# A change to a kernel

A Trainium2 kernel in Tile for eight cores. Each change is traced through the code before it is run; then its result is given, and at the end why.

## The inputs

From the reference program:

~~~python
kernel_name = 'mk_adaln_d1_jaxref_r4_8ba7d6'
~~~

The reference program's inputs, by name, type and shape, before any split over the cores:

~~~text
L0_attn_x: bfloat16 [1, 4096, 256]
L0_attn_Wq: bfloat16 [256, 256]
L0_attn_Wk: bfloat16 [256, 256]
L0_attn_Wv: bfloat16 [256, 256]
L0_attn_Wo: bfloat16 [256, 256]
L0_ffn_ln_scale: bfloat16 [256]
L0_ffn_ln_bias: bfloat16 [256]
L0_ffn_attn_w: bfloat16 [256, 256]
L0_ffn_attn_b: bfloat16 [256]
L0_ffn_gate_w: bfloat16 [8, 256]
L0_ffn_w1: bfloat16 [8, 256, 1024]
L0_ffn_b1: bfloat16 [8, 1024]
L0_ffn_w2: bfloat16 [8, 1024, 256]
L0_ffn_b2: bfloat16 [8, 256]
L0_ffn_next_w: bfloat16 [256, 256]
L0_ffn_next_b: bfloat16 [256]
L0_c: bfloat16 [1, 256]
L0_wmod: bfloat16 [256, 1536]
~~~

## The kernel

This version passes the check below.

~~~python
import numpy as np
import ml_dtypes
import concourse.bass as bass
from concourse import mybir
FP32 = mybir.dt.float32
BF16 = mybir.dt.bfloat16
ALU = mybir.AluOpType
ACT = mybir.ActivationFunctionType
ENG = mybir.EngineType
SHIFT = 45.0
SCALE = 0.25
S, D, H, HD = 4096, 256, 16, 16
def input_shard_spec():
    return {}
def _consts():
    bf = ml_dtypes.bfloat16
    inv = 1.0 / 10000.0 ** (np.arange(0, HD, 2, dtype=np.float64) / HD)
    ang = np.arange(S, dtype=np.float64)[:, None] * inv[None, :]
    cos = np.repeat(np.cos(ang), 2, axis=1).T
    sin = np.repeat(np.sin(ang), 2, axis=1).T
    ktab = np.tile(np.concatenate([cos, sin], 0), (4, 1)).astype(np.float32)
    qtab = np.zeros((8, 128, 2, 512), np.float32)
    for i in range(8):
        qtab[i, :, 0] = np.tile(cos[:, i::8], (8, 1))
        qtab[i, :, 1] = np.tile(sin[:, i::8], (8, 1))
    ident = np.eye(128, dtype=np.float32)
    pk = np.zeros((128, 256), np.float32)
    qa = np.zeros((128, 256), np.float32)
    qb = np.zeros((128, 256), np.float32)
    for g2 in range(2):
        for g in range(4):
            base = g2 * 64 + g * 16
            col = g2 * 128 + g * 32
            for d in range(16):
                pk[base + d, col + d] = 1
                pk[base + d, col + 16 + d] = 1
                qa[base + d, col + d] = 1
                qb[base + d, col + 16 + d] = 1
                if d % 2 == 0:
                    qb[base + d + 1, col + d] = -1
                    qa[base + d + 1, col + 16 + d] = 1
                else:
                    qb[base + d - 1, col + d] = 1
                    qa[base + d - 1, col + 16 + d] = -1
    perm = np.concatenate([pk, qa, qb, ident], 1).astype(bf)
    mA = np.zeros((8, 128, 128), np.float32)
    mI = np.zeros((128, 16), np.float32)
    p = np.arange(128)
    for g in range(4):
        mI[32 * g : 32 * g + 16] = np.eye(16)
        for i in range(8):
            for jj in range(16):
                mA[i, 32 * g + jj] = np.where(p > 8 * jj + i, -1e30, 0.0)
    ei = np.zeros((128, 2, 128), np.float32)
    for t2 in range(2):
        for e4 in range(4):
            ei[t2 * 4 + e4, t2, e4 * 32 : e4 * 32 + 32] = 1
    return ktab, qtab, perm, mA.astype(bf), mI.astype(bf), ei.astype(bf), ident
def _pack(segs):
    units, cur, room = [], [], 512
    for kt, lo, hi in segs:
        while lo < hi:
            n = min(room, hi - lo)
            cur.append((kt, lo, lo + n))
            lo += n
            room -= n
            if room == 0:
                units.append(cur)
                cur, room = [], 512
    if cur:
        units.append(cur)
    return units
UNITS_A = _pack([(kt, 16 * kt, 512) for kt in range(32)])
UNITS_B = _pack(
    [(kt, 16 * kt, 384) for kt in range(24)] + [(kt, max(384, 16 * kt), 512) for kt in range(32)]
)
def kernel(tc, ins, outs):
    nc = tc.nc
    out = outs[0]
    x = ins["L0_attn_x"][0]
    ktab, qtab, perm, mA, mI, ei, identf = _consts()
    ktab_d = nc.inline_tensor(ktab, name="ktab_c")
    qtab_d = nc.inline_tensor(qtab, name="qtab_c")
    perm_d = nc.inline_tensor(perm, name="perm_c")
    mA_d = nc.inline_tensor(mA, name="mask_a_c")
    mI_d = nc.inline_tensor(mI, name="mask_i_c")
    ei_d = nc.inline_tensor(ei, name="ei_c")
    idf_d = nc.inline_tensor(identf, name="identf_c")
    pid = nc.sync.partition_id()
    with (
        tc.sbuf_pool(name="const", bufs=1) as cp,
        tc.sbuf_pool(name="work", bufs=2) as wp,
        tc.sbuf_pool(name="pbuf", bufs=5) as pp,
        tc.psum_pool(name="ps_s", bufs=2) as ps_s,
        tc.psum_pool(name="ps_o", bufs=1) as ps_o,
        tc.psum_pool(name="ps_m", bufs=2) as ps_m,
        tc.manual_schedule(engines={ENG.PE, ENG.Activation, ENG.DVE}),
    ):
        early_cm = tc.sbuf_pool(name="early", bufs=1)
        ep = early_cm.__enter__()
        def psm(dt=FP32):
            return ps_m.tile([128, 512 if dt == FP32 else 1024], dt, name="m", tag="m")
        perm_t = cp.tile([128, 896], BF16, name="perm_t")
        ident = perm_t[:, 768:896]
        cT = cp.tile([128, 2], BF16, name="cT")
        wk_n = ep.tile([128, 2, 256], BF16, name="wk_n", tag="wkn")
        wq_n = ep.tile([128, 2, 256], BF16, name="wq_n", tag="wqn")
        wv_n = ep.tile([128, 2, 256], BF16, name="wv_n", tag="wvn")
        wmod = ep.tile([128, 2, 1536], BF16, name="wmod")
        x_own = cp.tile([128, 4, 256], BF16, name="x_own")
        xc = [None] * 8
        ct = [None] * 8
        qt_t = ep.tile([128, 2, 512], FP32, name="qt_t")
        mA_t = cp.tile([128, 128], BF16, name="mA_t")
        mI_t = cp.tile([128, 16], BF16, name="mI_t")
        ei_t = cp.tile([128, 2, 128], BF16, name="ei_t")
        idf = cp.tile([128, 128], FP32, name="idf")
        w1 = cp.tile([128, 8, 2, 1024], BF16, name="w1")
        b1p = cp.tile([128, 1024], BF16, name="b1p")
        b2p = cp.tile([128, 256], BF16, name="b2p")
        nbp = cp.tile([128, 256], BF16, name="nbp")
        one0 = cp.tile([128, 128], BF16, name="one0")
        lnsc = cp.tile([128, 2], BF16, name="lnsc")
        lnbi = cp.tile([128, 2], BF16, name="lnbi")
        attb = cp.tile([128, 2], BF16, name="attb")
        def ldw(t, name, eng):
            eng.dma_start(out=t[:], in_=ins[name].rearrange("(k p) d -> p k d", p=128))
        def ldx(c, eng=nc.sync):
            xc[c] = ep.tile([128, 4, 256], BF16, name=f"x{c}", tag="x", bufs=3)
            eng.dma_start(out=xc[c][:], in_=x[512 * c : 512 * c + 512, :].rearrange("(t p) d -> p t d", p=128))
        def ldct(c):
            ct[c] = ep.tile([128, 512], FP32, name=f"ct{c}", tag="ct", bufs=2)
            nc.sync.dma_start(out=ct[c][:], in_=ktab_d[:, 512 * c : 512 * c + 512])
        wm = ins["L0_wmod"].rearrange("(k p) d -> p k d", p=128)
        nc.sync.dma_start(
            out=x_own[:],
            in_=x.rearrange("(t p i) d -> i p t d", i=8, p=128)[bass.ds(pid, 1)].rearrange("i p t d -> p (i t) d"),
        )
        ldx(0, nc.scalar)
        ldw(wk_n, "L0_attn_Wk", nc.scalar)
        nc.sync.dma_start(out=perm_t[:], in_=perm_d[:, :])
        ldw(wq_n, "L0_attn_Wq", nc.scalar)
        nc.scalar.dma_start(out=cT[:], in_=ins["L0_c"][0, :].rearrange("(k p) -> p k", p=128))
        nc.scalar.dma_start(out=wmod[:, :, 0:512], in_=wm[:, :, 0:512])
        ldct(0)
        nc.sync.dma_start(out=qt_t[:], in_=qtab_d[bass.ds(pid, 1)].rearrange("i p a n -> p (i a) n"))
        ldw(wv_n, "L0_attn_Wv", nc.sync)
        nc.sync.dma_start(out=mA_t[:], in_=mA_d[bass.ds(pid, 1)].rearrange("i p n -> p (i n)"))
        nc.sync.dma_start(out=mI_t[:], in_=mI_d[:, :])
        ldx(1)
        ldct(1)
        ldx(2)
        def late_loads():
            nc.sync.dma_start(out=wmod[:, :, 512:1536], in_=wm[:, :, 512:1536])
            nc.sync.dma_start(out=idf[:], in_=idf_d[:, :])
            nc.sync.dma_start(out=ei_t[:], in_=ei_d[:, :, :])
            nc.sync.dma_start(out=b1p[0:8, :], in_=ins["L0_ffn_b1"][:, :])
            nc.sync.dma_start(out=b2p[0:8, :], in_=ins["L0_ffn_b2"][:, :])
            nc.sync.dma_start(out=nbp[0:1, :], in_=ins["L0_ffn_next_b"].rearrange("(o d) -> o d", o=1))
            for t, n in ((lnsc, "L0_ffn_ln_scale"), (lnbi, "L0_ffn_ln_bias"), (attb, "L0_ffn_attn_b")):
                nc.sync.dma_start(out=t[:], in_=ins[n].rearrange("(k p) -> p k", p=128))
        def load_w1():
            for e in range(8):
                nc.sync.dma_start(out=w1[:, e], in_=ins["L0_ffn_w1"][e].rearrange("(k p) h -> p k h", p=128))
        nhalf = cp.tile([128, 8], FP32, name="nhalf")
        nc.gpsimd.memset(nhalf[:], -0.5)
        zer = cp.tile([128, 128], BF16, name="zer")
        nc.gpsimd.memset(zer[:], 0.0)
        c32 = cp.tile([128, 2], FP32, name="c32")
        ex = cp.tile([128, 2], FP32, name="ex")
        sc = cp.tile([128, 2], BF16, name="sc")
        nc.gpsimd.tensor_copy(out=c32[:], in_=cT[:])
        nc.scalar.activation(out=ex[:], in_=c32[:], func=ACT.Exp, scale=-1.0)
        modc = cp.tile([128, 4], FP32, name="modc")
        def silu():
            nc.vector.tensor_scalar(out=ex[:], in0=ex[:], scalar1=1.0, scalar2=None, op0=ALU.add)
            nc.vector.reciprocal(out=ex[:], in_=ex[:])
            nc.vector.tensor_mul(sc[:], c32[:], ex[:])
        def mod_cols():
            mps = psm()
            for m in range(4):
                for k in range(2):
                    nc.tensor.matmul(
                        mps[:, m : m + 1], lhsT=wmod[:, k, 128 * m : 128 * m + 128], rhs=sc[:, k : k + 1],
                        start=(k == 0), stop=(k == 1),
                    )
            nc.scalar.copy(out=modc[:, 0:2], in_=mps[:, 0:2])
            nc.scalar.activation(out=modc[:, 2:4], in_=mps[:, 2:4], func=ACT.Identity, bias=1.0)
        WK = ep.tile([128, 2, 512], BF16, name="WK")
        WQA = ep.tile([128, 2, 512], BF16, name="WQA")
        WQB = ep.tile([128, 2, 512], BF16, name="WQB")
        WV = ep.tile([128, 2, 256], BF16, name="WV")
        def wprep(dst, src, po, n, banks):
            for dk in range(2):
                for hf in range(2):
                    nc.tensor.matmul(
                        banks[dk][:, hf * n : hf * n + n], lhsT=src[:, hf, 128 * dk : 128 * dk + 128],
                        rhs=perm_t[:, po : po + n], start=True, stop=True,
                    )
            for dk in range(2):
                nc.scalar.copy(out=dst[:, dk, :], in_=banks[dk][:, 0 : 2 * n])
        def sbanks():
            sp = ps_s.tile([128, 2, 512], FP32, name="sp", tag="sp")
            return [sp[:, 0, :], sp[:, 1, :]]
        def rstd(mv, nt, name, pool):
            ve = pool.tile([128, nt], FP32, name="ve_" + name, tag=f"ve{nt}")
            rs = pool.tile([128, nt], FP32, name="rs_" + name, tag=f"rs{nt}")
            nc.vector.tensor_scalar(out=ve[:], in0=mv[:, :, 1], scalar1=1e-5, scalar2=None, op0=ALU.add)
            nc.gpsimd.tensor_tensor(out=rs[:], in0=ve[:], in1=nhalf[:, 0:nt], op=ALU.pow)
            return rs
        Z = {}
        def normed(src, name, key):
            st = wp.tile([128, 4, 6], FP32, name="st_" + name, tag="st4")
            mv = wp.tile([128, 4, 2], FP32, name="mv_" + name, tag="mv4")
            for t in range(2):
                nc.vector.bn_stats(out=st[:, t, :], in_=src[:, t, :])
            yield
            for t in range(2, 4):
                nc.vector.bn_stats(out=st[:, t, :], in_=src[:, t, :])
            for t in range(4):
                nc.vector.bn_aggr(out=mv[:, t, :], in_=st[:, t, :])
            rs = rstd(mv, 4, name, wp)
            yield
            z = ep.tile([128, 4, 256], BF16, name="z_" + name, tag="z4", bufs=3)
            Z[key] = z
            for t in range(4):
                nc.vector.tensor_scalar(
                    out=z[:, t, :], in0=src[:, t, :], scalar1=mv[:, t, 0:1], scalar2=rs[:, t : t + 1],
                    op0=ALU.subtract, op1=ALU.mult,
                )
                if t % 2:
                    yield
        def step(g):
            if g is not None:
                next(g, None)
        hT = [ep.tile([128, 2, 512], BF16, name=f"hT{c}", tag=f"hT{c}") for c in range(8)]
        hTo = ep.tile([128, 2, 512], BF16, name="hTo")
        def transp(z, dst, act=False):
            ps = psm(BF16)
            for dk in range(2):
                for t in range(4):
                    nc.tensor.transpose(
                        ps[:, dk * 512 + t * 128 : dk * 512 + t * 128 + 128], z[:, t, 128 * dk : 128 * dk + 128], ident
                    )
            for dk in range(2):
                if act:
                    nc.scalar.activation(
                        out=dst[:, dk, :], in_=ps[:, dk * 512 : dk * 512 + 512], func=ACT.Identity,
                        scale=modc[:, 2 + dk : 3 + dk], bias=modc[:, dk : dk + 1],
                    )
                else:
                    nc.vector.tensor_scalar(
                        out=dst[:, dk, :], in0=ps[:, dk * 512 : dk * 512 + 512],
                        scalar1=modc[:, 2 + dk : 3 + dk], scalar2=modc[:, dk : dk + 1], op0=ALU.mult, op1=ALU.add,
                    )
        KT = [[cp.tile([128, 512], BF16, name=f"KT{G}_{c}", tag=f"KT{G}_{c}") for c in range(8)] for G in range(4)]
        QT = [cp.tile([128, 512], BF16, name=f"QT{G}", tag=f"QT{G}") for G in range(4)]
        VA = [cp.tile([128, 4, 16, 17], BF16, name=f"VA{c}", tag=f"VA{c}") for c in range(8)]
        def kproj(G, c):
            ps = psm()
            for dk in range(2):
                nc.tensor.matmul(
                    ps[:], lhsT=WK[:, dk, 128 * G : 128 * G + 128], rhs=hT[c][:, dk, :], start=(dk == 0), stop=(dk == 1)
                )
            nc.vector.tensor_tensor(out=KT[G][c][:], in0=ps[:], in1=ct[c][:], op=ALU.mult)
        def vproj(c, half):
            ps = psm()
            for tt in range(2):
                t = half * 2 + tt
                for dk in range(2):
                    nc.tensor.matmul(
                        ps[:, tt * 256 : tt * 256 + 256], lhsT=hT[c][:, dk, 128 * t : 128 * t + 128], rhs=WV[:, dk, :],
                        start=(dk == 0), stop=(dk == 1),
                    )
            nc.vector.tensor_copy(
                out=VA[c][:, 2 * half : 2 * half + 2, :, 0:16],
                in_=ps[:].rearrange("p (t h d) -> p t h d", t=2, h=16),
            )
        def qproj(G):
            pa, pb = psm(), psm()
            for w, ps in ((WQA, pa), (WQB, pb)):
                for dk in range(2):
                    nc.tensor.matmul(
                        ps[:], lhsT=w[:, dk, 128 * G : 128 * G + 128], rhs=hTo[:, dk, :], start=(dk == 0), stop=(dk == 1)
                    )
            ta = ep.tile([128, 512], FP32, name="ta", tag="ta")
            tb = ep.tile([128, 512], FP32, name="tb", tag="tb")
            nc.vector.tensor_tensor(out=ta[:], in0=pa[:], in1=qt_t[:, 0, :], op=ALU.mult)
            nc.vector.tensor_tensor(out=tb[:], in0=pb[:], in1=qt_t[:, 1, :], op=ALU.mult)
            nc.vector.tensor_tensor(out=QT[G][:], in0=ta[:], in1=tb[:], op=ALU.add)
        nc.gpsimd.memset(VA[0][:, :, :, 16:17], 1.0)
        n0, no = normed(xc[0], "x0", 0), normed(x_own, "own", "own")
        wprep(WQA, wq_n, 256, 256, sbanks())
        ob0 = [ps_o.tile([128, 512], FP32, name=f"wt{k}", tag=f"ot{k}") for k in range(2)]
        wprep(WQB, wq_n, 512, 256, ob0)
        step(no)
        step(no)
        step(n0)
        silu()
        step(no)
        step(no)
        step(n0)
        mod_cols()
        transp(Z["own"], hTo, act=True)
        wprep(WK, wk_n, 0, 256, sbanks())
        step(n0)
        step(n0)
        transp(Z[0], hT[0])
        qproj(0)
        kproj(0, 0)
        wprep(WV, wv_n, 768, 128, sbanks())
        kproj(1, 0)
        qproj(1)
        n1 = normed(xc[1], "x1", 1)
        step(n1)
        step(n1)
        for t in (b1p, b2p, nbp, one0):
            nc.gpsimd.memset(t[:], 0.0)
        nc.gpsimd.memset(one0[0:1, :], 1.0)
        for c in range(1, 8):
            nc.gpsimd.memset(VA[c][:, :, :, 16:17], 1.0)
        late_loads()
        GA = cp.tile([128, 256], FP32, name="GA")
        SB = cp.tile([128, 256], FP32, name="SB")
        CB1 = cp.tile([128, 256], FP32, name="CB1")
        GB = cp.tile([128, 256], FP32, name="GB")
        WOP = cp.tile([128, 2, 256], BF16, name="WOP")
        WA = cp.tile([128, 2, 256], BF16, name="WA")
        WN = cp.tile([128, 2, 256], BF16, name="WN")
        def bg_mod():
            scb = ep.tile([128, 2, 128], BF16, name="scb")
            nc.vector.tensor_copy(out=scb[:], in_=sc[:].unsqueeze(2).to_broadcast([128, 2, 128]))
            tmp = ep.tile([128, 2, 256], FP32, name="gtmp")
            for i, (d0, d1) in enumerate(((GA, SB), (CB1, GB))):
                ps = psm()
                for k in range(2):
                    nc.tensor.matmul(
                        ps[:], lhsT=scb[:, k, :], rhs=wmod[:, k, 512 + 512 * i : 1024 + 512 * i],
                        start=(k == 0), stop=(k == 1),
                    )
                for j, d in enumerate((d0, d1)):
                    src = ps[:, 256 * j : 256 * j + 256]
                    if d is SB:
                        nc.vector.tensor_copy(out=d[:], in_=src)
                    elif d is CB1:
                        nc.vector.tensor_scalar(out=d[:], in0=src, scalar1=1.0, scalar2=None, op0=ALU.add)
                    else:
                        nc.vector.tensor_scalar(
                            out=tmp[:, 0, :], in0=src, scalar1=0.0, scalar2=2.0, op0=ALU.is_ge, op1=ALU.mult
                        )
                        nc.vector.tensor_scalar(
                            out=tmp[:, 1, :], in0=src, scalar1=-1.0, scalar2=None, op0=ALU.mult
                        )
                        nc.vector.tensor_tensor(out=tmp[:, 1, :], in0=tmp[:, 1, :], in1=src, op=ALU.max)
                        nc.vector.tensor_scalar(
                            out=tmp[:, 1, :], in0=tmp[:, 1, :], scalar1=0.25, scalar2=None, op0=ALU.max
                        )
                        nc.vector.scalar_tensor_tensor(
                            out=d[:], in0=tmp[:, 0, :], scalar=-1.0, in1=tmp[:, 1, :], op0=ALU.add, op1=ALU.mult
                        )
                yield
        def bg_wt(dst, src, gain):
            ps = psm(BF16)
            for k in range(2):
                for hf in range(2):
                    nc.tensor.transpose(
                        ps[:, k * 256 + hf * 128 : k * 256 + hf * 128 + 128], src[:, hf, 128 * k : 128 * k + 128], ident
                    )
            for k in range(2):
                if gain is None:
                    nc.vector.tensor_copy(out=dst[:, k, :], in_=ps[:, 256 * k : 256 * k + 256])
                else:
                    nc.vector.tensor_tensor(out=dst[:, k, :], in0=ps[:, 256 * k : 256 * k + 256], in1=gain[:], op=ALU.mult)
            yield
        def bg_chunk(c, nx):
            transp(Z[c], hT[c])
            step(nx)
            yield
            kproj(0, c)
            step(nx)
            yield
            vproj(c, 0)
            step(nx)
            yield
            vproj(c, 1)
            step(nx)
            yield
            kproj(1, c)
            yield
        def bg_all():
            vproj(0, 0)
            step(n1)
            yield
            vproj(0, 1)
            step(n1)
            yield
            for c in range(1, 8):
                if c + 2 < 8:
                    ldx(c + 2)
                if c + 1 < 8:
                    ldct(c + 1)
                nx = normed(xc[c + 1], f"x{c + 1}", c + 1) if c + 1 < 8 else None
                yield from bg_chunk(c, nx)
            ldct(0)
            load_w1()
            for G in (2, 3):
                qproj(G)
                yield
                kproj(G, 0)
                yield
        def bg_b():
            wo_n = ep.tile([128, 2, 256], BF16, name="wo_n", tag="wkn")
            wa_n = ep.tile([128, 2, 256], BF16, name="wa_n", tag="wqn")
            wn_n = ep.tile([128, 2, 256], BF16, name="wn_n", tag="wvn")
            ldw(wo_n, "L0_attn_Wo", nc.sync)
            ldw(wa_n, "L0_ffn_attn_w", nc.sync)
            ldw(wn_n, "L0_ffn_next_w", nc.sync)
            for c in range(1, 8):
                if c == 1:
                    ldct(1)
                if c < 7:
                    ldct(c + 1)
                for G in (2, 3):
                    kproj(G, c)
                    yield
                if c == 3:
                    yield from bg_mod()
                    yield from bg_wt(WOP, wo_n, GA)
            yield from bg_wt(WA, wa_n, None)
            yield from bg_wt(WN, wn_n, None)
            early_cm.__exit__(None, None, None)
            late_cm = tc.sbuf_pool(name="late", bufs=1, reuse_waits="tile")
            lp = late_cm.__enter__()
            late.append(late_cm)
            late.append(lp)
            w2 = lp.tile([128, 8, 8, 256], BF16, name="w2")
            late.append(w2)
            for e in range(8):
                nc.sync.dma_start(out=w2[:, e], in_=ins["L0_ffn_w2"][e].rearrange("(k p) d -> p k d", p=128))
            ready.append(1)
        late = []
        ready = []
        OD = [cp.tile([128, 512], FP32, name=f"OD{G}", tag=f"OD{G}") for G in range(4)]
        bgq = []
        clock = [0]
        def add_bg(g):
            bgq.append([0, g])
        def bg():
            for ent in bgq:
                if ent[0] <= clock[0]:
                    try:
                        d = next(ent[1])
                        ent[0] = clock[0] + (d or 0)
                        return True
                    except StopIteration:
                        bgq.remove(ent)
                        return bg()
            return False
        def scores(unit, G, pr):
            sp = ps_s.tile([128, 2, 512], FP32, name="sp", tag="sp")
            off = 0
            offs = []
            for kt, lo, hi in unit:
                n = hi - lo
                c, kk = kt // 4, kt % 4
                diag = lo == 16 * kt
                for hh in range(2):
                    g = 2 * pr + hh
                    r = slice(32 * g, 32 * g + 32)
                    nc.tensor.matmul(
                        sp[:, hh, off : off + n], lhsT=KT[G][c][r, 128 * kk : 128 * kk + 128], rhs=QT[G][r, lo:hi],
                        start=True, stop=not diag, skip_group_check=True,
                    )
                if diag:
                    for hh in range(2):
                        g = 2 * pr + hh
                        r = slice(32 * g, 32 * g + 32)
                        nc.tensor.matmul(
                            sp[:, hh, off : off + 16], lhsT=mA_t[r, :], rhs=mI_t[r, :],
                            start=False, stop=True, skip_group_check=True,
                        )
                offs.append((kt, off, lo, hi))
                off += n
            pt = pp.tile([128, 2, 512], BF16, name="pt", tag="pt")
            nc.scalar.activation(out=pt[:, :, 0:off], in_=sp[:, :, 0:off], func=ACT.Exp, scale=SCALE, bias=-SHIFT)
            return (G, pr, offs, pt)
        def pv(ot, item):
            for n_i in range(len(item[0][2])):
                for G, pr, offs, pt in item:
                    kt, off, lo, hi = offs[n_i]
                    c, kk = kt // 4, kt % 4
                    for hh in range(2):
                        g = 2 * pr + hh
                        nc.tensor.matmul(
                            ot[G][32 * g : 32 * g + 17, lo:hi], lhsT=VA[c][:, kk, 4 * G + g, :],
                            rhs=pt[:, hh, off : off + hi - lo], start=False, stop=(kt == 31), skip_group_check=True,
                        )
        OT = {}
        pend = []
        def flush(hook):
            it = pend.pop(0)
            G = it[0][0]
            if G not in OT:
                OT[G] = ps_o.tile([128, 512], FP32, name=f"ot{G}", tag=f"ot{G % 2}")
                nc.tensor.matmul(
                    OT[G][:], lhsT=zer[:], rhs=KT[0][0][:], start=True, stop=False, skip_group_check=True
                )
            pv(OT, it)
            for kt, off, lo, hi in it[0][2]:
                if kt % 8 == 7 and lo // 128 == kt // 8:
                    t = kt // 8
                    nc.vector.tensor_copy(out=OD[G][:, 128 * t : 128 * t + 128], in_=OT[G][:, 128 * t : 128 * t + 128])
                    hook(G, t)
        def run_pass(units, groups, rate, hook, acc=0.0):
            for unit in units:
                for G in groups:
                    clock[0] += 1
                    a = scores(unit, G, 0)
                    if len(pend) >= 2:
                        flush(hook)
                    acc += rate / 2
                    if acc >= 1:
                        acc -= 1
                        bg()
                    b = scores(unit, G, 1)
                    acc += rate / 2
                    if acc >= 1:
                        acc -= 1
                        bg()
                    pend.append([a, b])
        add_bg(bg_all())
        run_pass(UNITS_A, (0, 1), 1.25, lambda G, t: None, acc=-0.5)
        add_bg(bg_b())
        X2 = [cp.tile([128, 256], FP32, name=f"X2_{t}", tag=f"X2_{t}") for t in range(4)]
        XA = [cp.tile([128, 2, 128], BF16, name=f"XA_{t}", tag=f"XA_{t}") for t in range(4)]
        def post(t, fast=False):
            pt = psm()
            for G in range(4):
                nc.tensor.transpose(pt[:, 128 * G : 128 * G + 128], OD[G][:, 128 * t : 128 * t + 128], idf[:])
            ov = pt[:].rearrange("p (h d) -> p h d", d=32)
            rec = wp.tile([128, 16], FP32, name="rec")
            nc.vector.reciprocal(out=rec[:], in_=ov[:, :, 16])
            on = wp.tile([128, 16, 16], BF16, name="on")
            nc.vector.tensor_tensor(
                out=on[:], in0=ov[:, :, 0:16], in1=rec[:].unsqueeze(2).to_broadcast([128, 16, 16]), op=ALU.mult
            )
            yield 2
            p2 = psm(BF16)
            onf = on[:].rearrange("p h d -> p (h d)")
            for k in range(2):
                nc.tensor.transpose(p2[:, 128 * k : 128 * k + 128], onf[:, 128 * k : 128 * k + 128], ident)
            onT = wp.tile([128, 256], BF16, name="onT")
            nc.vector.tensor_copy(out=onT[:], in_=p2[:, 0:256])
            yield 1
            p3 = psm()
            for k in range(2):
                nc.tensor.matmul(
                    p3[:, 0:256], lhsT=onT[:, 128 * k : 128 * k + 128], rhs=WOP[:, k, :], start=(k == 0), stop=(k == 1)
                )
            nc.vector.tensor_tensor(out=X2[t][:], in0=p3[:, 0:256], in1=x_own[:, t, :], op=ALU.add)
            st = wp.tile([128, 6], FP32, name="st1", tag="st1")
            mv = wp.tile([128, 1, 2], FP32, name="mv1", tag="mv1")
            nc.vector.bn_stats(out=st[:], in_=X2[t][:])
            nc.vector.bn_aggr(out=mv[:, 0, :], in_=st[:])
            rs = rstd(mv, 1, f"a{t}", wp)
            y = wp.tile([128, 256], FP32, name="y")
            nc.vector.scalar_tensor_tensor(
                out=y[:], in0=X2[t][:], scalar=mv[:, 0, 0:1], in1=CB1[:], op0=ALU.subtract, op1=ALU.mult
            )
            yield 1
            fl = wp.tile([128, 256], FP32, name="fl")
            nc.vector.scalar_tensor_tensor(
                out=fl[:], in0=y[:], scalar=rs[:, 0:1], in1=SB[:], op0=ALU.mult, op1=ALU.add
            )
            flb = wp.tile([128, 256], BF16, name="flb")
            if fast:
                nc.scalar.copy(out=flb[:], in_=fl[:])
            else:
                nc.gpsimd.tensor_copy(out=flb[:], in_=fl[:])
            st2 = wp.tile([128, 6], FP32, name="st2", tag="st1")
            mv2 = wp.tile([128, 1, 2], FP32, name="mv2", tag="mv1")
            nc.vector.bn_stats(out=st2[:], in_=fl[:])
            nc.vector.bn_aggr(out=mv2[:, 0, :], in_=st2[:])
            rs2 = rstd(mv2, 1, f"b{t}", wp)
            yield 1
            z2 = wp.tile([128, 256], BF16, name="z2")
            nc.vector.tensor_scalar(
                out=z2[:], in0=fl[:], scalar1=mv2[:, 0, 0:1], scalar2=rs2[:, 0:1], op0=ALU.subtract, op1=ALU.mult
            )
            yield 1
            p4 = psm(BF16)
            for k in range(2):
                nc.tensor.transpose(p4[:, 128 * k : 128 * k + 128], z2[:, 128 * k : 128 * k + 128], ident)
            zT = wp.tile([128, 2, 128], BF16, name="zT")
            for k in range(2):
                if fast and k == 0:
                    nc.scalar.activation(
                        out=zT[:, k, :], in_=p4[:, 128 * k : 128 * k + 128], func=ACT.Identity,
                        scale=lnsc32[:, k : k + 1], bias=lnbi32[:, k : k + 1],
                    )
                else:
                    nc.vector.tensor_scalar(
                        out=zT[:, k, :], in0=p4[:, 128 * k : 128 * k + 128],
                        scalar1=lnsc32[:, k : k + 1], scalar2=lnbi32[:, k : k + 1], op0=ALU.mult, op1=ALU.add,
                    )
            yield 1
            p5 = psm()
            for m in range(2):
                o = p5[:, 128 * m : 128 * m + 128]
                nc.tensor.matmul(o, lhsT=flb[:, 128 * m : 128 * m + 128], rhs=ident, start=True, stop=False)
                for k in range(2):
                    nc.tensor.matmul(o, lhsT=WA[:, k, 128 * m : 128 * m + 128], rhs=zT[:, k, :], start=False, stop=(k == 1))
            for m in range(2):
                if fast and m == 0:
                    nc.scalar.activation(
                        out=XA[t][:, m, :], in_=p5[:, 128 * m : 128 * m + 128], func=ACT.Identity,
                        bias=attb32[:, m : m + 1],
                    )
                else:
                    nc.vector.tensor_scalar(
                        out=XA[t][:, m, :], in0=p5[:, 128 * m : 128 * m + 128], scalar1=attb32[:, m : m + 1],
                        scalar2=None, op0=ALU.add,
                    )
            yield 1
        lnsc32 = cp.tile([128, 2], FP32, name="lnsc32")
        lnbi32 = cp.tile([128, 2], FP32, name="lnbi32")
        attb32 = cp.tile([128, 2], FP32, name="attb32")
        nc.gpsimd.tensor_copy(out=lnsc32[:], in_=lnsc[:])
        nc.gpsimd.tensor_copy(out=lnbi32[:], in_=lnbi[:])
        nc.gpsimd.tensor_copy(out=attb32[:], in_=attb[:])
        posts = []
        HP = [None] * 4
        def ffn1_mm(t, mh, o_all):
            e0 = 4 * (t % 2)
            for mm in range(4):
                m = mh * 4 + mm
                o = o_all[:, 128 * mm : 128 * mm + 128]
                nc.tensor.matmul(
                    o, lhsT=b1p[:, 128 * m : 128 * m + 128], rhs=ei_t[:, t % 2, :], start=True, stop=False,
                    skip_group_check=True,
                )
                for e in range(4):
                    for k in range(2):
                        nc.tensor.matmul(
                            o[:, 32 * e : 32 * e + 32], lhsT=w1[:, e0 + e, k, 128 * m : 128 * m + 128],
                            rhs=XA[t][:, k, 32 * e : 32 * e + 32], start=False, stop=(k == 1), skip_group_check=True,
                        )
        def pre_ffn(t):
            yield from post(t)
            while not ready:
                yield 1
            HP[t] = late[1].tile([128, 2, 512], FP32, name=f"HP{t}", tag=f"HP{t}")
            for mh in range(2):
                ps = psm()
                ffn1_mm(t, mh, ps)
                nc.vector.tensor_copy(out=HP[t][:, mh, :], in_=ps[:])
                yield 1
        def hook(G, t):
            if G == 3:
                if t < 3:
                    g = pre_ffn(t)
                    add_bg(g)
                else:
                    g = post(t, fast=True)
                posts.append(g)
        run_pass(UNITS_B, (2, 3), 2.0, hook)
        while pend:
            flush(hook)
        late_cm, lp, w2 = late
        obA = lp.tile([128, 512], BF16, name="obA")
        ob = [obA[:, 256 * t : 256 * t + 256] for t in range(2)]
        ob += [lp.tile([128, 256], BF16, name=f"ob{t}", tag=f"ob{t}")[:] for t in (2, 3)]
        evA = lp.tile([128, 8, 512], BF16, name="evA")
        ev2 = lp.tile([128, 8, 256], BF16, name="ev2")
        ev3 = lp.tile([128, 8, 256], BF16, name="ev3")
        slot = [0]
        def pst(dt=FP32):
            slot[0] += 1
            n = 512 if dt == FP32 else 1024
            if slot[0] % 2:
                return psm(dt)
            k = (slot[0] // 2) % 2
            return ps_o.tile([128, n], dt, name="ox", tag=f"ot{k}")
        def ffn(t):
            hg = lp.tile([128, 8, 128], BF16, name="hg", tag="hg", bufs=3)
            e0 = 4 * (t % 2)
            hv = hg[:].rearrange("p m n -> p (m n)")
            if HP[t] is not None:
                for mh in range(2):
                    nc.scalar.activation(out=hv[:, 512 * mh : 512 * mh + 512], in_=HP[t][:, mh, :], func=ACT.Gelu)
            else:
                ps = ps_s.tile([128, 2, 512], FP32, name="sp", tag="sp")
                for mh in range(2):
                    ffn1_mm(t, mh, ps[:, mh, :])
                    nc.scalar.activation(out=hv[:, 512 * mh : 512 * mh + 512], in_=ps[:, mh, :], func=ACT.Gelu)
            yield
            p6 = pst()
            nc.tensor.matmul(p6[:, 0:256], lhsT=ei_t[:, t % 2, :], rhs=b2p[:], start=True, stop=False, skip_group_check=True)
            for m in range(8):
                for e in range(4):
                    nc.tensor.matmul(
                        p6[32 * e : 32 * e + 32, 0:256], lhsT=hg[:, m, 32 * e : 32 * e + 32], rhs=w2[:, e0 + e, m, :],
                        start=False, stop=(m == 7), skip_group_check=True,
                    )
            eo = wp.tile([128, 256], BF16, name="eo")
            nc.vector.tensor_copy(out=eo[:], in_=p6[:, 0:256])
            yield
            p7 = pst(BF16)
            for k in range(2):
                nc.tensor.transpose(p7[:, 128 * k : 128 * k + 128], eo[:, 128 * k : 128 * k + 128], ident)
            eoT = wp.tile([128, 256], BF16, name="eoT")
            nc.vector.tensor_copy(out=eoT[:], in_=p7[:, 0:256])
            yield
            p8 = pst()
            nc.tensor.matmul(p8[:, 0:256], lhsT=one0[:], rhs=nbp[:], start=True, stop=False)
            for k in range(2):
                nc.tensor.matmul(
                    p8[:, 0:256], lhsT=eoT[:, 128 * k : 128 * k + 128], rhs=WN[:, k, :], start=False, stop=(k == 1)
                )
            ge = wp.tile([128, 256], FP32, name="ge")
            nc.scalar.activation(out=ge[:], in_=p8[:, 0:256], func=ACT.Gelu)
            nc.vector.tensor_tensor(out=ge[:], in0=ge[:], in1=GB[:], op=ALU.mult)
            nc.vector.tensor_tensor(out=ob[t], in0=ge[:], in1=X2[t][:], op=ALU.add)
            yield
        def gather(dst, src, rows):
            with tc.collective(replica_groups=[list(range(8))], shared_outs=[dst], sems=1) as cc:
                (recv,) = cc.sems
                inc = cc.remote_dma_broadcast_einops(dst, src, remote_sem=recv, repeat="R p f -> S p R f")
                cc.wait_inc(recv, inc, acquire=[dst])
            for t, e in rows:
                nc.sync.dma_start(out=out[0, 1024 * t : 1024 * t + 1024, :].rearrange("(p i) d -> p i d", i=8), in_=e)
        def drain(n):
            while bgq and n:
                clock[0] += 4
                bg()
                n -= 1
        p3 = posts[3]
        f = [ffn(t) for t in range(3)]
        next(p3)
        drain(1)
        next(p3)
        next(f[0])
        next(p3)
        next(f[1])
        drain(2)
        next(p3)
        drain(100)
        next(f[0])
        next(p3)
        next(f[1])
        next(f[0])
        next(p3)
        next(f[0])
        next(p3, None)
        next(f[2])
        f3 = ffn(3)
        next(f3)
        next(f[1])
        next(f[1])
        gather(evA[:], obA[:], [(t, evA[:, :, 256 * t : 256 * t + 256]) for t in range(2)])
        next(f[2])
        next(f3)
        next(f[2])
        next(f3)
        next(f[2])
        gather(ev2[:], ob[2], [(2, ev2[:])])
        next(f3)
        gather(ev3[:], ob[3], [(3, ev3[:])])
        late_cm.__exit__(None, None, None)
~~~

## The check

Each version is built for the chip and then run in the instruction-level simulator with its race detector on. The run must end, and the outputs must be finite and agree with the reference within bounds. A version can fail by a data race, a semaphore race, a deadlock, NaN or inf, wrong values, a read of memory that it has not written, or a refusal by the build. The simulator fills memory that was never written with NaN and refuses most reads of bytes that still belong to an earlier tile. Tile gives a tile its slot at its first write; tiles of one tag take their slots in the order in which the code first writes them, while other ready work may be reordered; a deadlock over slots is found when the kernel is built.

## Change 1, to the kernel above

~~~diff
--- before.py
+++ after.py
@@ -44,13 +44,15 @@
                     qa[base + d - 1, col + 16 + d] = -1
     perm = np.concatenate([pk, qa, qb, ident], 1).astype(bf)
     mA = np.zeros((8, 128, 128), np.float32)
-    mI = np.zeros((128, 16), np.float32)
+    mI = np.zeros((128, 18), np.float32)
     p = np.arange(128)
-    for g in range(4):
-        mI[32 * g : 32 * g + 16] = np.eye(16)
+    for h in range(2):
+        mI[64 * h : 64 * h + 16, 0:16] = np.eye(16)
+        mI[64 * h : 64 * h + 32, 16] = 1
+        mI[64 * h + 32 : 64 * h + 64, 17] = 1
         for i in range(8):
             for jj in range(16):
-                mA[i, 32 * g + jj] = np.where(p > 8 * jj + i, -1e30, 0.0)
+                mA[i, 64 * h + jj] = np.where(p > 8 * jj + i, -1e30, 0.0)
     ei = np.zeros((128, 2, 128), np.float32)
     for t2 in range(2):
         for e4 in range(4):
@@ -112,7 +114,7 @@
         ct = [None] * 8
         qt_t = ep.tile([128, 2, 512], FP32, name="qt_t")
         mA_t = cp.tile([128, 128], BF16, name="mA_t")
-        mI_t = cp.tile([128, 16], BF16, name="mI_t")
+        mI_t = cp.tile([128, 18], BF16, name="mI_t")
         ei_t = cp.tile([128, 2, 128], BF16, name="ei_t")
         idf = cp.tile([128, 128], FP32, name="idf")
         w1 = cp.tile([128, 8, 2, 1024], BF16, name="w1")
@@ -171,6 +173,8 @@
         sc = cp.tile([128, 2], BF16, name="sc")
         nc.gpsimd.tensor_copy(out=c32[:], in_=cT[:])
         nc.scalar.activation(out=ex[:], in_=c32[:], func=ACT.Exp, scale=-1.0)
+        par = cp.tile([128, 2], FP32, name="par")
+        nc.gpsimd.tensor_copy(out=par[:], in_=mI_t[:, 16:18])
         modc = cp.tile([128, 4], FP32, name="modc")
         def silu():
             nc.vector.tensor_scalar(out=ex[:], in0=ex[:], scalar1=1.0, scalar2=None, op0=ALU.add)
@@ -254,7 +258,7 @@
                         scalar1=modc[:, 2 + dk : 3 + dk], scalar2=modc[:, dk : dk + 1], op0=ALU.mult, op1=ALU.add,
                     )
         KT = [[cp.tile([128, 512], BF16, name=f"KT{G}_{c}", tag=f"KT{G}_{c}") for c in range(8)] for G in range(4)]
-        QT = [cp.tile([128, 512], BF16, name=f"QT{G}", tag=f"QT{G}") for G in range(4)]
+        QT = [cp.tile([128, 2, 512], BF16, name=f"QT{G}", tag=f"QT{G}") for G in range(4)]
         VA = [cp.tile([128, 4, 16, 17], BF16, name=f"VA{c}", tag=f"VA{c}") for c in range(8)]
         def kproj(G, c):
             ps = psm()
@@ -287,7 +291,12 @@
             tb = ep.tile([128, 512], FP32, name="tb", tag="tb")
             nc.vector.tensor_tensor(out=ta[:], in0=pa[:], in1=qt_t[:, 0, :], op=ALU.mult)
             nc.vector.tensor_tensor(out=tb[:], in0=pb[:], in1=qt_t[:, 1, :], op=ALU.mult)
-            nc.vector.tensor_tensor(out=QT[G][:], in0=ta[:], in1=tb[:], op=ALU.add)
+            tq = ep.tile([128, 512], BF16, name="tq", tag="tq")
+            nc.vector.tensor_tensor(out=tq[:], in0=ta[:], in1=tb[:], op=ALU.add)
+            for k in range(2):
+                nc.vector.tensor_scalar(
+                    out=QT[G][:, k, :], in0=tq[:], scalar1=par[:, k : k + 1], scalar2=None, op0=ALU.mult
+                )
         nc.gpsimd.memset(VA[0][:, :, :, 16:17], 1.0)
         n0, no = normed(xc[0], "x0", 0), normed(x_own, "own", "own")
         wprep(WQA, wq_n, 256, 256, sbanks())
@@ -422,12 +431,17 @@
                     ldct(c + 1)
                 for G in (2, 3):
                     kproj(G, c)
-                    yield
-                if c == 3:
-                    yield from bg_mod()
-                    yield from bg_wt(WOP, wo_n, GA)
-            yield from bg_wt(WA, wa_n, None)
-            yield from bg_wt(WN, wn_n, None)
+                    yield 1
+                if c == 1:
+                    for _ in bg_mod():
+                        yield 1
+                if c == 2:
+                    for _ in bg_wt(WOP, wo_n, GA):
+                        yield 1
+                    for _ in bg_wt(WA, wa_n, None):
+                        yield 1
+            for _ in bg_wt(WN, wn_n, None):
+                yield 1
             early_cm.__exit__(None, None, None)
             late_cm = tc.sbuf_pool(name="late", bufs=1, reuse_waits="tile")
             lp = late_cm.__enter__()
@@ -465,18 +479,16 @@
                 c, kk = kt // 4, kt % 4
                 diag = lo == 16 * kt
                 for hh in range(2):
-                    g = 2 * pr + hh
-                    r = slice(32 * g, 32 * g + 32)
+                    r = slice(64 * hh, 64 * hh + 64)
                     nc.tensor.matmul(
-                        sp[:, hh, off : off + n], lhsT=KT[G][c][r, 128 * kk : 128 * kk + 128], rhs=QT[G][r, lo:hi],
+                        sp[:, hh, off : off + n], lhsT=KT[G][c][r, 128 * kk : 128 * kk + 128], rhs=QT[G][r, pr, lo:hi],
                         start=True, stop=not diag, skip_group_check=True,
                     )
                 if diag:
                     for hh in range(2):
-                        g = 2 * pr + hh
-                        r = slice(32 * g, 32 * g + 32)
+                        r = slice(64 * hh, 64 * hh + 64)
                         nc.tensor.matmul(
-                            sp[:, hh, off : off + 16], lhsT=mA_t[r, :], rhs=mI_t[r, :],
+                            sp[:, hh, off : off + 16], lhsT=mA_t[r, :], rhs=mI_t[r, 0:16],
                             start=False, stop=True, skip_group_check=True,
                         )
                 offs.append((kt, off, lo, hi))
@@ -490,7 +502,7 @@
                     kt, off, lo, hi = offs[n_i]
                     c, kk = kt // 4, kt % 4
                     for hh in range(2):
-                        g = 2 * pr + hh
+                        g = pr + 2 * hh
                         nc.tensor.matmul(
                             ot[G][32 * g : 32 * g + 17, lo:hi], lhsT=VA[c][:, kk, 4 * G + g, :],
                             rhs=pt[:, hh, off : off + hi - lo], start=False, stop=(kt == 31), skip_group_check=True,
@@ -511,7 +523,7 @@
                     t = kt // 8
                     nc.vector.tensor_copy(out=OD[G][:, 128 * t : 128 * t + 128], in_=OT[G][:, 128 * t : 128 * t + 128])
                     hook(G, t)
-        def run_pass(units, groups, rate, hook, acc=0.0):
+        def run_pass(units, groups, rate, hook, acc=0.0, slow=None):
             for unit in units:
                 for G in groups:
                     clock[0] += 1
@@ -521,16 +533,21 @@
                     acc += rate / 2
                     if acc >= 1:
                         acc -= 1
+                        if slow is None or next(slow, 0) == 0:
+                            bg()
+                    elif slow is not None:
                         bg()
                     b = scores(unit, G, 1)
                     acc += rate / 2
                     if acc >= 1:
                         acc -= 1
+                        if slow is None or next(slow, 0) == 0:
+                            bg()
+                    elif slow is not None:
                         bg()
                     pend.append([a, b])
         add_bg(bg_all())
         run_pass(UNITS_A, (0, 1), 1.25, lambda G, t: None, acc=-0.5)
-        add_bg(bg_b())
         X2 = [cp.tile([128, 256], FP32, name=f"X2_{t}", tag=f"X2_{t}") for t in range(4)]
         XA = [cp.tile([128, 2, 128], BF16, name=f"XA_{t}", tag=f"XA_{t}") for t in range(4)]
         def post(t, fast=False):
@@ -663,7 +680,10 @@
                 else:
                     g = post(t, fast=True)
                 posts.append(g)
-        run_pass(UNITS_B, (2, 3), 2.0, hook)
+        slow = bg_b()
+        run_pass(UNITS_B, (2, 3), 0.85, hook, slow=slow)
+        for _ in slow:
+            pass
         while pend:
             flush(hook)
         late_cm, lp, w2 = late
@@ -671,8 +691,6 @@
         ob = [obA[:, 256 * t : 256 * t + 256] for t in range(2)]
         ob += [lp.tile([128, 256], BF16, name=f"ob{t}", tag=f"ob{t}")[:] for t in (2, 3)]
         evA = lp.tile([128, 8, 512], BF16, name="evA")
-        ev2 = lp.tile([128, 8, 256], BF16, name="ev2")
-        ev3 = lp.tile([128, 8, 256], BF16, name="ev3")
         slot = [0]
         def pst(dt=FP32):
             slot[0] += 1
@@ -753,6 +771,8 @@
         next(f[0])
         next(p3, None)
         next(f[2])
+        ev2 = lp.tile([128, 8, 256], BF16, name="ev2", tag="HP2")
+        ev3 = lp.tile([128, 8, 256], BF16, name="ev3", tag="HP0")
         f3 = ffn(3)
         next(f3)
         next(f[1])
~~~

### Trace

1. Hunks in order.
- `mI` grows to 18 columns, with the identity at rows 64h. `mA` puts its mask rows at 64h+jj.
- `mI_t` becomes [128, 18]. `par` [128, 2] FP32 is copied by gpsimd from `mI_t[:, 16:18]`.
- `QT[G]` becomes [128, 2, 512]. `qproj` writes a new early tile `tq`, then two masked copies.
- `bg_b` yields 1 everywhere. `bg_mod` moves to c==1, and WOP and WA move to c==2.
- `scores` uses 64-row slices. `pv` uses g = pr + 2*hh.
- `run_pass` gains `slow`. Pass B runs `bg_b` at rate 0.85 and gives `bg()` the other half-steps.
- `ev2` and `ev3` move to tags HP2 and HP0, and their tile() calls come later.

2. Mask and head algebra. `par` column 0 is 1 on partitions 0-31 and 64-95; column 1 is 1 on 32-63 and 96-127. For pr=1, hh=1 the slice is 64:128, and `QT[G][r, 1]` is nonzero only on 96-127, which is head 3. `g = pr + 2 * hh` gives 3. For pr=0, hh=1 it gives 2, rows 64-95. The other 32 rows multiply finite K values by zero. All 128 rows of KT come from `kproj`, so no NaN enters the product. Mask: rows 64h+jj of mA meet `eye(16)` in rows 64h to 64h+15, and the other rows of both are zero from `np.zeros`. Each mask is therefore added once, as before.

3. Are the 64-row operands legal? They start at partitions 0 and 64 with K=64; the Trainium skill allows 64-row tiling and ties the row tile to the start partition. The skill also warns that different row tiles must not write one bank at the same time. Here hh=0 writes `sp[:, 0, :]` and hh=1 writes `sp[:, 1, :]`, each 2048 B and so separate banks. The mask matmul for an hh uses the same row tile as its score matmul.

4. `par`: who writes its source? `nc.sync.dma_start(out=mI_t[:], in_=mI_d[:, :])` stands above the copy, and Tile orders the two. The first reader is `qproj(0)`, emitted later. `tq`, `par` and QT all start at partition 0, so the DVE quadrant question does not arise. `tq` is BF16, and a product with 1 or 0 is exact.

5. Space, in bytes per partition. Const: about 121,500 (w1 32768, KT 32768, VA 17408, QT 8192, OD 8192, the rest about 22,170). Work: 13,840. Pbuf: 10,240. Early: 59,392 before scb, gtmp and tq, then +512 +2048 +1024 = 62,976. Late: w2 32768 + HP 12288 + obA/ob 2048 + evA 8192 + hg 6144 = 61,440. The early peak is 121,500+13,840+10,240+62,976 = 208,556, under about 212,800. The earlier version peaked in late at 117,390+13,840+10,240+69,632 = 211,102, so the peak falls by about 2.5 KB; the padding of `par` and `tq` does not use that up.

6. Pass A is unchanged: with slow None the `elif` never fires. 17 units × 2 groups × 1.25 − 0.5 = 42 calls against 41 yields in `bg_all`, so it is used up.

7. Is any KT[2/3][c] read before its `kproj` is emitted? `acc` grows 0.425 per half-step, and half-step h = 4u + 2·(group index) + 1 or 2. Slow calls land at h = 3, 5, 8, 10, 12, 15, 17, 19, 22, 24, 26, 29, 31, 33, 36, 38, 40 (or 41), 43, 45, 48. Their contents: K(2,1), K(3,1), mod, mod, K(2,2), K(3,2), WOP, WA, K(2,3), K(3,3), K(2,4), K(3,4), K(2,5), K(3,5), K(2,6), K(3,6), K(2,7), K(3,7), WN, tail.

8. Columns of UNITS_B before each chunk: c1 1440 (unit 2), c2 2624 (unit 5), c3 3552 (unit 6), c4 4224 (unit 8), c5 4640 (unit 9), c6 7872 (unit 15), c7 8288 (unit 16). The limit is h ≤ 4u for G2 and 4u+2 for G3.
- c1: 3 ≤ 8 and 5 ≤ 10.
- c2: 12 ≤ 20 and 15 ≤ 22.
- c3: 22 ≤ 24 and 24 ≤ 26, the tightest.
- c4: 26 ≤ 32 and 29 ≤ 34.
- c5: 31 ≤ 36 and 33 ≤ 38.
- c6 and c7: by 38 and 43, against 60 and more.
Every write precedes its reads.

9. Do the posts find their weights? Post 0 is hooked when unit 4 of G3 is flushed, in iteration 11 before h=23. CB1, SB and GA are out by h=10, WOP by 17, WA by 19. WN is read only in the FFN.

10. Is HP half written when `ffn` tests `HP[t] is not None`? By hand: P0 steps at h=23, 27, 30, 32, 34, 35, 37, then polls until `ready` at h=48. HP0 is written in iterations 24 and 25. P1 (hooked at iteration 17) first steps at h=42 and again at iteration 24; its HP1 halves fall in iterations 30 and 31. P2 starts in iteration 26 and ends its post at iteration 33. `drain(1)` writes the first half of HP2 and `drain(2)` the second. f[0] and f[1] find full tiles, and f[2] starts after `drain(100)`.

11. Could interleaved posts lock the two-slot work tags? P0 has issued its last work tile before P1 begins. P2 trails P1: P1's flb is allocated in step 4 and last read at iteration 29, while P2 reaches step 4 at iteration 30. No third live tile is ever asked for.

12. Early exit at call 20: K(3,7) and WN are already emitted, and the queued posts touch no early tile. The ct order (ldct(1), ldct(2), then one per c) is as before, with each reused slot's readers emitted first.

13. HP2 → `ev2`, HP0 → `ev3`: 8·256·2 = 4096 B equals 2·512·4. HP2's last reader is the Gelu in the first `next(f[2])`, and HP0's is in the first `next(f[0])`, both emitted before the new tile() calls. Could a peer broadcast into an HP2 still being read? The slot is released only after that Gelu, `shared_outs=[dst]` names the tile, and Tile's collectives carry ready signals that peers wait for. The ready code itself is not printed. evA already lies on reused early memory in the same way. The Gelu waits on no peer, so no cycle forms.

14. Weighing: no fault was found. The riskiest access is the remote write into the old HP slots, closed by the collective's declared destination and the slot release; next is KT[2][3] at h=22 against 24, closed by the count in step 8. The forecast is that this version passes.

Verdict before the run: it passes the check (chance of passing: 84 in 100).

### Result

The version passed the check.

## Why change 1 passed

A near version read memory that it had not written, or went out of bounds:

~~~text
concourse.bass_interp.WorkerFailure: Worker process crashed during simulation: 1 (exit code 1), 2 (exit code 1), 3 (exit code 1), 4 (exit code 1), 5 (exit code 1), 6 (exit code 1), 7 (exit code 1), 8 (exit code 1)
Worker 1 raised RuntimeError: Attempt to read data for sbuf tensor WA_408 (id: 120) accessed memory that's uninitialized
(The other workers' errors are in this exception's `raised`, and on stderr.)
~~~

From that version to this one:

~~~diff
--- before.py
+++ after.py
@@ -433,12 +433,12 @@
                     kproj(G, c)
                     yield 1
-                if c == 2:
+                if c == 1:
                     for _ in bg_mod():
                         yield 1
-                if c == 3:
+                if c == 2:
                     for _ in bg_wt(WOP, wo_n, GA):
                         yield 1
-            for _ in bg_wt(WA, wa_n, None):
-                yield 1
+                    for _ in bg_wt(WA, wa_n, None):
+                        yield 1
             for _ in bg_wt(WN, wn_n, None):
                 yield 1
~~~

The place most likely to break was the matmul in `post` that reads `WA[:, k, 128 * m : 128 * m + 128]`. Tile builds dependencies from emission order, so a read emitted before any write has nothing to wait for.

With `rate` 0.85, `bg_b` advances at half-steps 3, 5, 8, 10, 12, 15, 17, 19 and so on. Under `if c == 2:`, `bg_wt(WA, wa_n, None)` is its eighth call, at half-step 19. Post 0 is hooked just before half-step 23, and its seventh step, the one that reads WA, comes at half-step 37.

In the near version `bg_mod` ran at c==2, WOP at c==3, and WA only after the loop over c. WA was then the eighteenth call, at half-step 43, six after that read. The message names exactly this tile: "sbuf tensor WA_408 ... uninitialized". The message does not name the reader; by this count it is post 0, since post 1 reaches its own read of WA only at half-step 57.

Before change 1, `add_bg(bg_b())` stood ahead of every post in `bgq` and ran at each half-step, finishing near 20.

The rule comes from the code and from the checker, which refuses unwritten bytes.

On a chip. No chip run of this version is shown, and a pass in the simulator leaves that open.

The trace in hindsight. The forecast was right. Step 9 decided it, on the schedule of step 7: WA by 19, before post 0 starts.

Step 10 is false in "again at iteration 24". The call at half-step 48 exhausts `slow`, so `next(slow, 0)` gives 0 and `bg()` runs P1's second step in iteration 23. It is false too in "HP1 halves fall in iterations 30 and 31": they fall in 29 and 30.

Step 11 is false in "last read at iteration 29": P1's seventh step is in iteration 28, still before P2's fourth step in 30. None of these changes a conclusion.

The pass settles for the simulator the doubt of step 13 about broadcasts into reused HP slots; its ready signals are not printed code.

To carry over. When background emission is slowed or split into separately paced generators, count the half-step at which each constant tile is first written against the first step of the other generator that reads it.
